# A change to a kernel

A Trainium2 kernel in raw Bass. Each change is traced through the code before it is run; then its result is given, and at the end why.

## The inputs

From the reference program:

~~~python
kernel_name = 'mk_hybrid_d2_jaxref_r8_87a45f'
~~~

The reference program's inputs, by name, type and shape:

~~~text
L0_attn_a_x: float32 [4, 1024, 128]
L0_attn_a_ln_g: float32 [128]
L0_attn_a_ln_b: float32 [128]
L0_attn_a_w_qkv: float32 [128, 384]
L0_attn_a_b_qkv: float32 [384]
L0_attn_a_w_rel: float32 [8, 16]
L0_attn_a_w_out: float32 [128, 128]
L0_attn_a_b_out: float32 [128]
L0_attn_b_rms_w: float32 [128]
L0_attn_b_in_W: float32 [128, 512]
L0_attn_b_in_b: float32 [512]
L0_attn_b_conv_w: float32 [256, 4]
L0_attn_b_conv_b: float32 [256]
L0_attn_b_A_log: float32 [256, 16]
L0_attn_b_dbc_W: float32 [256, 48]
L0_attn_b_dbc_b: float32 [48]
L0_attn_b_dup_W: float32 [16, 256]
L0_attn_b_dup_b: float32 [256]
L0_attn_b_out_W: float32 [256, 128]
L0_attn_b_out_b: float32 [128]
L0_ffn_router_w: float32 [8, 128]
L0_ffn_w13: float32 [8, 128, 512]
L0_ffn_w2: float32 [8, 256, 128]
L1_attn_a_Wq: float32 [128, 128]
L1_attn_a_bq: float32 [128]
L1_attn_a_Wk: float32 [128, 128]
L1_attn_a_bk: float32 [128]
L1_attn_a_Wv: float32 [128, 128]
L1_attn_a_bv: float32 [128]
L1_attn_a_Wg: float32 [128, 3]
L1_attn_a_bg: float32 [3]
L1_attn_a_Wo: float32 [128, 128]
L1_attn_a_bo: float32 [128]
L1_attn_b_q_proj_w: float32 [128, 128]
L1_attn_b_k_proj_w: float32 [128, 128]
L1_attn_b_v_proj_w: float32 [128, 128]
L1_attn_b_b_proj_w: float32 [4, 128]
L1_attn_b_q_conv_w: float32 [128, 4]
L1_attn_b_k_conv_w: float32 [128, 4]
L1_attn_b_v_conv_w: float32 [128, 4]
L1_attn_b_fir_w3: float32 [128, 3]
L1_attn_b_fir_w7: float32 [128, 7]
L1_attn_b_fir_w15: float32 [128, 15]
L1_attn_b_fir_w31: float32 [128, 31]
L1_attn_b_gate_w1: float32 [256, 152]
L1_attn_b_gate_b1: float32 [256]
L1_attn_b_gate_w2: float32 [24, 256]
L1_attn_b_gate_b2: float32 [24]
L1_attn_b_gate_log_temp: float32 [4]
L1_attn_b_alpha_stat: float32 [6]
L1_attn_b_o_norm_w: float32 [32]
L1_attn_b_o_proj_w: float32 [128, 128]
L1_ffn_w1_w: float32 [512, 128]
L1_ffn_w1_s: float32 [512]
L1_ffn_w2_w: float32 [512, 128]
L1_ffn_w2_s: float32 [512]
L1_ffn_h1_w: float32 [512, 512]
L1_ffn_h1_s: float32 [512]
L1_ffn_h2_w: float32 [512, 512]
L1_ffn_h2_s: float32 [512]
L1_ffn_w3_w: float32 [128, 512]
L1_ffn_w3_s: float32 [128]
~~~

## The kernel

This version passes the check below. Parts that the changes do not touch are left out, as marked.

~~~python
from collections import Counter, defaultdict
from contextlib import ExitStack
import itertools
import math
import numpy as np
import concourse.bass as bass
from concourse import mybir
F32 = mybir.dt.float32
BF16 = mybir.dt.bfloat16
F16 = mybir.dt.float16
U32 = mybir.dt.uint32
ALU = mybir.AluOpType
ACT = mybir.ActivationFunctionType
AX_X = mybir.AxisListType.X
P = 128
B, T, D = 4, 1024, 128
TILES = B * T // P
TPB = T // P
BANK = 512
CHUNKS = B * T // BANK
TPC = BANK // P
HALVES = T // BANK
# ... lines 23 to 27 left out
    def one(self):
        self.sent += 1
        return self.sem, 1
    def dma(self):
        self.sent += 16
        return self.sem, 16
    def at(self, n):
        return self.sem, self.base + n
# ... lines 36 to 42 left out
        made = []
# ... lines 44 to 54 left out
    made = 0
# ... lines 56 to 77 left out
        self.slots, self.n, self.over = slots, 0, Counter()
        self.before = [None] * len(slots)
    def take(self, by):
        at = self.n % len(self.slots)
        self.n += 1
        self.over[by] += 1
        earlier, self.before[at] = self.before[at], (by, self.over[by])
# ... lines 85 to 87 left out
        self.slot, self.n, self.earlier, self.over = slot, n, earlier, over
def wait_empty(pe, use, empty):
    if use.earlier:
        by, count = use.earlier
        pe.wait_ge(*empty[by].at(count))
class Banks:
    def __init__(self):
        self.n, self.before = Counter(), {}
# ... lines 96 to 106 left out
        for piece, after in zip(chain, chain[1:]):
            then[piece].append(after)
    for piece, needed in needs.items():
# ... lines 110 to 144 left out
        for begin, which, piece, part in ready:
# ... lines 146 to 155 left out
        _, which, begin, piece, part, filled = min(possible)
# ... lines 157 to 160 left out
        for one in names.split():
# ... lines 162 to 171 left out
        if frees(piece) in taken:
# ... lines 173 to 176 left out
def product_of_halves(pe, out, left, right, first=True, last=True):
    pairs = ((left[0], right[0]), (left[0], right[1]), (left[1], right[0]))
    for i, (a, b) in enumerate(pairs):
        made = pe.matmul(out, a, b, start=first and i == 0, stop=last and i == 2)
    return made
def banks(psum, n, first=0):
    return [psum[:, i, :] for i in range(first, first + n)]
class Norm:
    def __init__(self, net, sbuf, ring, xn, xT, second_eps=None, twice=None, gain=None, shift=None, held=TILES,
                 known=False):
        self.known = int(known)
        self.net, self.ring, self.xn, self.xT = net, ring, xn, xT
        self.second_eps, self.twice, self.gain, self.shift, self.held = second_eps, twice, gain, shift, held
# ... lines 190 to 201 left out
        for half in range(HALVES):
# ... lines 203 to 321 left out
HEADS = 16
# ... lines 323 to 326 left out
GROUP = 4
GROUPS = HEADS // GROUP
# ... lines 329 to 339 left out
        def sbuf(what, shape, dtype=F32):
            return stack.enter_context(nc.sbuf_tensor("attn_" + what, shape, dtype))
# ... lines 342 to 345 left out
        SLOTS = 2
# ... lines 347 to 357 left out
        gain = sbuf("gain", [P, 2])
# ... lines 359 to 362 left out
        ones = sbuf("ones", [1, P])
# ... lines 364 to 367 left out
        xT = sbuf("xT", [P, B * T])
# ... lines 369 to 379 left out
        mixed = sbuf("mixed", [P, 2, BANK])
# ... lines 381 to 385 left out
        xn = weights[:].rearrange("p a h (t d) -> p (a h t) d", d=P)
        norm = Norm(net, sbuf, (), xn, xT, gain=gain[:, 0:1], shift=gain[:, 1:2])
# ... lines 388 to 399 left out
        key_empty, score_empty = {"act": key_act}, {"dve": score_dve, "pe": warmed}
# ... lines 401 to 426 left out
                    yield "assemble", b + 1, 0
            if at == 2 and b + 1 < B and n in (2, 6, 10):
                yield "assemble", b + 1, 1 + n // 4
# ... lines 430 to 443 left out
                    yield "assemble", 0, g
# ... lines 445 to 491 left out
        key_ring, uses = Ring(banks(ps, 3, 4)), {}
        for piece in schedule():
# ... lines 494 to 501 left out
        one = lambda *piece: uses[piece][-1]
# ... lines 503 to 843 left out
EXPERTS, HIDDEN_E = 8, 256
EB = HIDDEN_E // P
def moe_stage(nc, net, name):
    with ExitStack() as stack:
        def sbuf(what, shape, dtype=F32):
            return stack.enter_context(nc.sbuf_tensor(f"{name}_{what}", shape, dtype))
        xn = sbuf("xn", [P, TILES, P])
        xT = sbuf("xT", [P, B * T])
# ... lines 852 to 868 left out
        ps = stack.enter_context(nc.psum_tensor(f"{name}_ps", [P, 8, BANK], F32))
        norm = Norm(net, sbuf, (), xn, xT)
# ... lines 871 to 926 left out
        uses = {}
        for piece in schedule():
# ... lines 929 to 1119 left out
RMS_EPS = 1e-6
# ... lines 1121 to 1139 left out
        chains.append([(what, b) for what in ("moments", "norm_root", "rescale", "apply", "features")])
# ... lines 1141 to 1144 left out
        first = "" if b else "first_"
        chains.append([piece for m in range(CB) for piece in
                       [("softplus", b, m), (first + "delta", b, m)]
                       + [(what, b, m, k) for k in range(2) for what in ("part", first + "rest")]])
# ... lines 1149 to 1178 left out
    for what in ("rates", "decay", "inputs", "scan", "product"):
# ... lines 1180 to 1203 left out
        return None if piece[0] in MAMBA_FILLED_BY.values() else (MAMBA_FILLED_BY.get(piece[0], piece[0]),) + piece[1:]
    return planned(chains, needs, MAMBA_COST, 0.008, {}, MAMBA_TABLE, banks_for, frees)
def mamba_stage(nc, net, known):
    with ExitStack() as stack_of:
        def sbuf(what, shape, dtype=F32):
            return stack_of.enter_context(nc.sbuf_tensor("mamba_" + what, shape, dtype))
        given = {}
        def load(what, shape, dtype=F32):
# ... lines 1212 to 1217 left out
        gain = load("gain", [P, 1])
# ... lines 1219 to 1231 left out
        xT = sbuf("xT", [P, T])
# ... lines 1233 to 1243 left out
        xn = sbuf("xn", [P, TPB, P])
        twice = sbuf("twice", [P, TPB, P])
# ... lines 1246 to 1253 stand in the diff
            "early_loaded loaded begun rates_made act_step dve_step pool_step steps_full steps_act steps_dve first_tapped x1_made "
            "raised logged first_delta first_times first_rested delta_made times_made copied rested "
# ... lines 1256 to 1276 left out
        for piece in order["pe"]:
# ... lines 1278 to 1283 left out
        with nc.Block() as block:
# ... lines 1285 to 1301 left out
                def wait_empty(use):
                    for key, count in use.earlier:
                        pe.wait_ge(*emptied[key].at(count))
# ... lines 1305 to 1378 left out
            def _(act):
# ... lines 1380 to 1415 left out
                def bc(b, i, half):
                    use = steps["bc", b, i, half]
                    _, into, bias, rows = into_of[i]
# ... lines 1419 to 1570 left out
BLOCK, PICKED = 32, 8
BLOCKS = T // BLOCK
# ... lines 1573 to 1575 left out
def sparse_stage(nc, net, known):
    with ExitStack() as stack:
        def sbuf(what, shape, dtype=F32):
            return stack.enter_context(nc.sbuf_tensor("sparse_" + what, shape, dtype))
        def internal(what, shape, dtype=F32):
            return nc.dram_tensor("sp_" + what, shape, dtype, kind="Internal").ap()
        dram = net.dram
        scale = HD ** -0.5
        SLOTS, PEAKS, PIECE = 2, 4, BANK // HD
        scratch = internal("halves", (B, 2, 2, P, T), F16)
        table_k = [internal("table_k%d" % b, (HEADS * BLOCKS, 2 * HD * BLOCK), F16) for b in range(B)]
# ... lines 1587 to 1593 stand in the diff
        gates_dram = internal("gates", (3, B * T))
        given = []
        def load(name, shape, dtype=F32, source=None):
            buffer = sbuf(name, shape, dtype)
            given.append((buffer, dram["s_" + name] if source is None else source))
# ... lines 1599 to 1607 left out
        block_sum = load("block_sum", [P, 32])
# ... lines 1609 to 1622 left out
        xT = sbuf("xT", [P, B * T])
# ... lines 1624 to 1629 left out
        means = sbuf("means", [P, 2, BLOCKS])
        mean_rows = sbuf("mean_rows", [P, 2, HEADS * BLOCKS])
        mean_rows_v = sbuf("mean_rows_v", [P, HEADS * BLOCKS])
        mean_values = sbuf("mean_values", [P, 2, GROUPS, 32])
# ... lines 1634 to 1640 stand in the diff
        score_rows = sbuf("score_rows", [GROUPS, GROUP, BLOCKS])
# ... lines 1642 to 1644 left out
        ones = sbuf("ones", [GROUPS, 1])
# ... lines 1646 to 1652 left out
        under = sbuf("under", [P, HALVES, 3, PIECE])
        gate_rows = sbuf("gate_rows", [P, HALVES, 3, PIECE])
        mixed = sbuf("mixed", [P, HALVES, BANK])
        xn = weights[:].rearrange("p a h (t d) -> p (a h t) d", d=P)
# ... lines 1657 to 1674 stand in the diff
        fill_in = net.signals("fill_in0 fill_in1")
# ... lines 1676 to 1681 left out
        key_empty = {"act": key_act, "dve": key_dve}
        score_empty = {"dve": score_dve}
        columns = lambda half: slice(half * BANK, (half + 1) * BANK)
# ... lines 1685 to 1688 left out
        PER_GROUP = 8
# ... lines 1690 to 1702 stand in the diff
                yield "v", b + 1, 0
# ... lines 1704 to 1750 stand in the diff
            yield None
            yield "split", b
        def among(work, *others):
            work, done = list(work), [0 for _ in others]
            others = [list(other) for other in others]
            for i, piece in enumerate(work):
                yield piece
                for n, other in enumerate(others):
                    while done[n] < (i + 1) * len(other) // len(work):
# ... lines 1760 to 1773 stand in the diff
                yield "assemble_picked", b + 1
# ... lines 1775 to 1793 left out
        places = {(0, 4): 12, (0, 6): 13, (1, 0): 14}
        def schedule():
# ... lines 1796 to 1804 left out
            for i in range(4):
                yield "qk", 0, i
# ... lines 1807 to 1809 left out
                yield "store", 0, n
# ... lines 1811 to 1834 stand in the diff
            def next_score():
                if scores:
                    _, g, half, unit = scores.pop(0)
                    yield "score", g, half, unit
# ... lines 1839 to 1842 left out
                        yield "turn_peaks", *waiting.pop()
# ... lines 1844 to 1850 stand in the diff
                for n in range(PER_GROUP):
# ... lines 1852 to 1885 left out
        key_ring, uses = Ring(banks(ps, 3, 4)), {}
# ... lines 1887 to 1893 stand in the diff
                 "numerators": (key_ring, "act", 2), "project": (score_ring, "dve", 1)}
        for piece in schedule():
# ... lines 1896 to 1898 left out
        one = lambda *piece: uses[piece][-1]
        with nc.Block() as block:
            @block.sync
            def _(sp):
                for n, (buffer, source) in enumerate(given):
                    sp.dma_start(buffer[:], source).then_inc(*(early_loads if n < early else loads).dma())
# ... lines 1905 to 1916 left out
                def table(b):
                    into = table_k[b].rearrange("(k h) (d s t) -> s (h d) k t", h=HEADS, s=2, d=HD)
# ... lines 1919 to 1924 left out
                def assemble(b, n):
                    if b < SLOTS:
                        return
                    slot, into = b % SLOTS, (q_stack, k_stack)[n]
                    sp.wait_ge(*key_full.at(one("exp", GROUPS * (b - SLOTS + 1) - 1, 1, 3, GROUP - 1).n))
                    sp.wait_ge(*stored[n].at(16 * (b + 1)))
                    for i, sides in enumerate(HALF_TERMS):
                        for h in range(GROUP):
# ... lines 1933 to 1959 stand in the diff
                    sp.dma_start(picked_v[b].rearrange("j (h d) t -> h j (d t)", d=HD),
                                 gathered_v[:]).then_inc(*picked_out.dma())
                def choose(b):
                    sp.wait_ge(*picked_out.at(32 * (b + 1)))
                    if b:
                        sp.wait_ge(*key_full.at(one("split", b - 1).n))
                    sp.dma_start(chosen_v[:].rearrange("p (j t) -> p j t", t=BLOCK),
                                 picked_v[b].rearrange("j p t -> p j t")).then_inc(*chosen_in.dma())
                def assemble_picked(b):
# ... lines 1969 to 1985 left out
                def below(b, half):
# ... lines 1987 to 1989 left out
                    for kind in range(2):
                        for h in range(GROUP):
                            at = 32 * h + HD
                            sp.dma_start(below_dram[b, half, kind, :, h, :].unsqueeze(0),
# ... lines 1994 to 2000 stand in the diff
                    sp.dma_start(under[:, half, 0, :], block_inverse[b, half].rearrange(
                        "h (c t) -> (h c) t", t=PIECE)).then_inc(*under_in[half].dma())
                    for k in range(3):
                        sp.dma_start(gate_rows[:, half, k, :], gates_dram[k, tokens(b, half)].rearrange(
                            "(c t) -> c t", t=PIECE).unsqueeze(0).broadcast_to(
                            [HEADS, HD, PIECE])).then_inc(*under_in[half].dma())
                def under_rows(b, half):
# ... lines 2008 to 2011 left out
                    sp.dma_start(under[:, half, 1:3, :], below_dram[b, half].rearrange(
                        "a g h (c t) -> (g h c) a t", t=PIECE)).then_inc(*under_in[half].dma())
# ... lines 2014 to 2018 left out
                def spread(b, half):
                    no = HALVES * b + half
                    sp.wait_ge(*factor_out.at(16 * (no + 1)))
                    if no:
# ... lines 2023 to 2034 stand in the diff
                    if piece in pieces:
                        pieces[piece](*at)
            @block.gpsimd
            def _(pool):
# ... lines 2039 to 2046 left out
                def qk(b, i):
# ... lines 2048 to 2057 left out
                def assemble(b, n):
# ... lines 2059 to 2066 left out
                def fetch(b):
# ... lines 2068 to 2094 left out
            def _(pe):
# ... lines 2096 to 2107 left out
                def qk(b, i):
# ... lines 2109 to 2120 left out
                def lay(b, c):
# ... lines 2122 to 2143 left out
                def block_turn(b, half):
# ... lines 2145 to 2151 left out
                def block_power(b, half, g):
                    use = one("block_power", b, half, g)
                    pe.wait_ge(*key_act.at(one("block_turn", b, half).over))
                    wait_empty(pe, use, key_empty)
                    pe.matmul(use.slot, mean_rows[:, b % 2, tile(g)], q_value[:, b % 2, columns(half)],
                              start=True, stop=False)
# ... lines 2158 to 2175 stand in the diff
                def locate(b):
                    use = one("locate", b)
                    pe.wait_ge(*ranked.at(b + 1))
                    wait_empty(pe, use, key_empty)
                    pe.matmul(use.slot[:, 0:1], top_apart[:].rearrange("g h c j -> g (h c j)"), ones[:],
                              start=True, stop=True).then_inc(*key_full.one())
                def warm(n, *step):
# ... lines 2183 to 2187 left out
                def lay_scores(b):
                    use = one("lay_scores", b)
                    pe.wait_ge(*scored.at(b + 1))
                    wait_empty(pe, use, key_empty)
                    pe.transpose(use.slot[0:GROUPS, 0:P], block_score[:], net.ident[:]).then_inc(*key_full.one())
                def split(b):
# ... lines 2194 to 2228 left out
                def score(g, half, unit):
# ... lines 2230 to 2243 left out
                def pair_of_heads(g, half, s, pair):
# ... lines 2245 to 2266 left out
                    def mask_keys(use):
                        begin = 0 if first else 1
# ... lines 2269 to 2289 left out
                def weigh(g, half, s):
                    b, head, kind = g // GROUPS, GROUP * (g % GROUPS), s // 2
# ... lines 2292 to 2321 left out
                def project(b, half):
# ... lines 2323 to 2325 left out
                    for j in range(TPC):
                        made = pe.matmul(use.slot[:, 0, tile(j)], mixed[:, half, tile(j)], w_out[:],
                                         start=True, stop=True)
# ... lines 2329 to 2336 stand in the diff
                for piece, *at in schedule():
                    if piece in pieces:
                        pieces[piece](*at)
            @block.scalar
            def _(act):
# ... lines 2342 to 2352 left out
                def qk(b, i):
# ... lines 2354 to 2374 left out
                def lay(b, c):
# ... lines 2376 to 2387 left out
                def block_turn(b, half):
                    use = one("block_turn", b, half)
                    act.wait_ge(*key_full.at(use.n))
                    act.copy(block_peak_rows[:, columns(half)], use.slot[0:2 * HEADS, :]).then_inc(*key_act.one())
                def block_power(b, half, g):
                    use = one("block_power", b, half, g)
                    if b >= 2:
                        act.wait_ge(*key_dve.at(one("block_score", b - 2, half, GROUPS - 1).over))
# ... lines 2396 to 2407 stand in the diff
                    act.copy(p_values[:, b, :, :, 0:HD], use.slot[:, 0:SELECTED].rearrange(
                        "p (j h d) -> p j h d", j=SELECTED // P, h=HEADS)).then_inc(*key_act.one())
                def turn_peaks(g, half):
# ... lines 2411 to 2414 left out
                    act.copy(peak_rows[:, at % PEAKS, :], use.slot[0:4 * GROUP, :]).then_inc(*key_act.one())
                def exp(g, half, s, h):
                    use, at = one("exp", g, half, s, h), step_no(g, half, s)
                    begin = P if s == 2 and half == 0 else 0
# ... lines 2419 to 2457 left out
            def _(dve):
                settle = Settled(dve, step)
                norm.begin(dve)
                def normalise_input(b):
                    norm.apply(dve, b)
                    if b == 0:
# ... lines 2464 to 2470 stand in the diff
                        dve.wait_ge(*early_loads.at(16 * early))
                        dve.tensor_scalar(b_qkv[:, 0:1], b_qkv[:, 0:1], scale, None, ALU.mult).then_inc(*begun.one())
# ... lines 2473 to 2490 left out
                def block_peaks(b, i):
                    use = one("block_peak", b, i)
                    dve.wait_ge(*score_full.at(use.n))
                    dve.tensor_reduce(block_peak[:, 2 * i:2 * i + 2, :], use.slot.rearrange(
                        "p j (h k) -> p j h k", k=BLOCKS), AX_X, ALU.max).then_inc(*score_dve.one())
                def block_parts(b):
                    dve.wait_ge(*score_dve.at(one("block_peak", b, 3).over))
                    if b:
                        dve.wait_ge(*key_full.at(one("block_turn", b - 1, 1).n))
                    settle(dve.tensor_scalar(block_peak_parts[:, :, :, 0], block_peak[:], -1.0, None, ALU.mult))
# ... lines 2501 to 2509 stand in the diff
                        dve.wait_ge(*key_full.at(one("block_out", b, half).n))
                    if b and half == g == 0:
                        dve.wait_ge(*scored.at(b))
                    here = powers[:, b % 2, half, g, :]
                    dve.wait_ge(*key_full.at(use.n))
# ... lines 2515 to 2525 stand in the diff
                def rank(b):
                    dve.wait_ge(*key_dve.at(one("lay_scores", b).over))
# ... lines 2528 to 2533 left out
                    if b:
                        dve.wait_ge(*key_full.at(one("locate", b - 1).n))
# ... lines 2536 to 2538 left out
                def locate(b):
# ... lines 2540 to 2545 left out
                def score(g, half, unit):
# ... lines 2547 to 2570 left out
                def project(b, half):
                    use = one("project", b, half)
                    first = b * TPB + half * TPC
                    x = net.residual[:, first:first + TPC, :].rearrange("p t d -> p (t d)")
                    dve.wait_ge(*biased.at(b + 1))
                    dve.wait_ge(*score_full.at(use.n))
# ... lines 2577 to 2583 stand in the diff
                    if piece in pieces:
# ... lines 2585 to 2587 left out
WB = WIDE // P
def ffn_stage(nc, net, name, stored=None):
    with ExitStack() as stack:
        def sbuf(what, shape, dtype=F32):
            return stack.enter_context(nc.sbuf_tensor(f"{name}_{what}", shape, dtype))
        xn = sbuf("xn", [P, TILES, P])
# ... lines 2594 to 2597 left out
        ps = stack.enter_context(nc.psum_tensor(f"{name}_ps", [P, 8, BANK], F32))
        norm = Norm(net, sbuf, (), xn, None)
# ... lines 2600 to 2645 left out
        ring, uses, splits, ended = Ring(banks(ps, 8)), {}, 0, {}
        first_split = {}
        for piece in schedule():
# ... lines 2649 to 2661 left out
        for piece in schedule():
# ... lines 2663 to 2862 left out
KH, KD, KC = 4, 32, 32
# ... lines 2864 to 2953 left out
        for _, _, k, half in scaled:
# ... lines 2955 to 2963 left out
    for no, (b, half) in enumerate(halves):
        before = halves[no - 1] if no else None
        first = ("stat", b, half, 0)
# ... lines 2967 to 2996 left out
        if piece[0] in ("cross", "keep"):
# ... lines 2998 to 3011 left out
def delta_stage(nc, net, known):
    with ExitStack() as stack:
        def sbuf(what, shape, dtype=F32):
            return stack.enter_context(nc.sbuf_tensor("delta_" + what, shape, dtype))
# ... lines 3016 to 3025 left out
        eye = load("eye", [P, KC])
# ... lines 3027 to 3037 left out
        xT = sbuf("xT", [P, B * T])
# ... lines 3039 to 3060 left out
        late = sbuf("late", [P, BANK])
# ... lines 3062 to 3071 left out
        xn = branch[:, 0:4, :].rearrange("p a (t d) -> p (a t) d", d=P)
        norm = Norm(net, sbuf, (), xn, xT, known=known)
# ... lines 3074 to 3083 left out
        columns = lambda half: slice(half * BANK, (half + 1) * BANK)
# ... lines 3085 to 3098 left out
        for piece in order["dve"]:
# ... lines 3100 to 3103 left out
        psum, uses, crosses = Banks(), {}, {}
        all_heads = ps[:, 0:CPT, 0:8 * KC].rearrange("p a (m t n) -> p a m t n", m=2, t=2)
        for piece in order["pe"]:
# ... lines 3107 to 3122 left out
        one = lambda *piece: uses[piece][-1]
# ... lines 3124 to 3170 left out
                def wait_empty(use):
                    for key, count in use.earlier:
                        pe.wait_ge(*emptied[key].at(count))
# ... lines 3174 to 3720 left out
def build_network(nc, dram, stages=STAGES):
    net = Net(nc, dram)
    with ExitStack() as stack:
        def load(name, shape):
            return stack.enter_context(nc.sbuf_tensor("w_" + name, shape, F32))
        net.residual = stack.enter_context(nc.sbuf_tensor("residual", [P, TILES, P], F32))
        net.ident = load("ident", [P, P])
        net.expert_rank = load("expert_rank", [P, EXPERTS])
        net.router = load("router", [P, EXPERTS])
        net.norm_buffers = [load("ln_" + name, shape) for name, shape in (
            ("stats", [P, TILES, 6]), ("moments", [P, TILES, 2]), ("std", [P, TILES]), ("inv", [P, TILES]), ("eps", [P, 2]))]
        net.first_in, net.rest_in = net.signals("first_in rest_in")
# ... lines 3733 to 3764 left out
def layouts(given):
    def flipped(name):
        return np.ascontiguousarray(np.asarray(given[name]).T)
    def columns(name, n=P):
        return np.ascontiguousarray(np.asarray(given[name]).reshape(-1, n).T)
# ... lines 3770 to 3837 left out
def constants():
# ... lines 3839 to 3848 left out
    bf, half = mybir.dt.np(BF16), mybir.dt.np(F16)
# ... lines 3850 to 3852 left out
    select = np.zeros((P, 2, 32), f)
    for h in range(GROUP):
        for d in range(HD):
            select[32 * h + d, 0, HD * h + d] = 1
            select[32 * h + HD, 1, HD * h + d] = 1
    c["head_select"] = select
    c["s_own"] = np.repeat(np.eye(HEADS, dtype=f), HD, 0)
    c["s_block_sum"] = np.kron(np.eye(GROUP, 32), np.ones((BLOCKS, 1))).astype(f)
    spread_peaks = np.zeros((2 * HEADS, GROUPS, P), f)
    for h in range(HEADS):
        spread_peaks[2 * h:2 * h + 2, h // GROUP, 32 * (h % GROUP):32 * (h % GROUP + 1)] = 1
    c["s_peak_spread"] = spread_peaks.astype(half)
    c["s_head_spread"] = np.kron(np.eye(P, HEADS).reshape(P, GROUPS, GROUP), np.ones(BLOCKS)).astype(f)
    head = GROUP * (np.arange(P) // PICKED % GROUPS) + np.arange(P) // 32
    c["s_row_step"] = np.stack([np.full(P, HEADS), head], 1).astype(f)
    i = np.arange(P)
    own_tile = np.where(i[None, :] <= i[:, None], 0.0, MASKED)
    before = np.where(i[None, :] > i[:, None], 0.0, MASKED)
    c["s_mask_q"] = np.stack([np.full((P, P), MASKED), own_tile, before, own_tile], 1).astype(bf)
    c["s_mask_k"] = np.stack([before.T, own_tile.T, before.T, own_tile.T], 1).astype(bf)
# ... lines 3873 to 3913 left out
~~~

## The check

Each version is built for the chip and then run in the instruction-level simulator with its race detector on. The run must end, and the outputs must be finite and agree with the reference within bounds. A version can fail by a data race, a semaphore race, a deadlock, NaN or inf, wrong values, a read of memory that it has not written, or a refusal by the build. The simulator fills memory that was never written with NaN and refuses most reads of bytes that still belong to an earlier tile.

## Change 1, to the kernel above

~~~diff
--- before.py
+++ after.py
@@ -1246,8 +1246,8 @@
         ps = stack_of.enter_context(nc.psum_tensor("mamba_ps", [P, 8, BANK], F32))
         pair = lambda i: ps[:, i:i + 2, :].rearrange("p a t -> p (a t)")
         summed = pair(6)
-        norm = Norm(net, sbuf, (), xn, xT, RMS_EPS, twice, gain[:, 0:1], held=TPB)
-        x = net.residual[:].rearrange("p t d -> p (t d)", known=known)
+        norm = Norm(net, sbuf, (), xn, xT, RMS_EPS, twice, gain[:, 0:1], held=TPB, known=known)
+        x = net.residual[:].rearrange("p t d -> p (t d)")
         (early_loaded, loaded, begun, rates_made, act_step, dve_step, pool_step, steps_full, steps_act, steps_dve, first_tapped, x1_made,
          raised, logged, first_delta, first_times, first_rested, delta_made, times_made, copied, rested,
          drive_made, scanned, product_made, gathered, gated, biased) = net.signals(
@@ -1587,7 +1587,6 @@
         table_v = [internal("table_v%d" % b, (HEADS * BLOCKS, HD * BLOCK)) for b in range(B)]
         picked_k = internal("picked_k", (B, HEADS * PICKED, 2 * HD * BLOCK), F16)
         picked_v = internal("picked_v", (B, PICKED, HEADS * HD, BLOCK))
-        block_below = internal("block_below", (B, HALVES, GROUPS, GROUP, BANK))
         block_inverse = internal("block_inverse", (B, HALVES, HEADS, BANK))
         below_dram = internal("below", (B, HALVES, 2, GROUPS, GROUP, BANK))
         factor_dram = internal("factor", (B, HALVES, 3, HEADS, BANK))
@@ -1634,7 +1633,6 @@
         block_peak = sbuf("block_peak", [P, TPB, HEADS])
         block_peak_parts = sbuf("block_peak_parts", [P, TPB, HEADS, 2], F16)
         block_peak_rows = sbuf("block_peak_rows", [2 * HEADS, T], F16)
-        block_under = sbuf("block_under", [P, HALVES, PIECE])
         factor = sbuf("factor", [P, 3, BANK])
         block_sums = sbuf("block_sums", [P, HALVES, GROUPS])
         block_score = sbuf("block_score", [P, GROUPS])
@@ -1657,18 +1655,17 @@
         gates = weights[:].rearrange("p a h q -> p (a h q)")[0:3, :]
         powers = sums[:].rearrange("p a g (h q) -> p a h g q", h=HALVES)
         compressed = xT[:].rearrange("p (b t) -> p b t", b=B)
-        block_rows = mixed
         block_inverse_rows = factor[:, 0:HALVES, :]
         numerators = q_value[:].rearrange("p h (a q) -> p h a q", a=2)
         ps = stack.enter_context(nc.psum_tensor("sparse_ps", [P, 8, BANK], F32))
         out_acc = ps[:, 7, :]
         norm = Norm(net, sbuf, (), xn, xT, known=known)
         (early_loads, loads, begun, key_full, key_act, key_dve, score_full, score_dve, halved, means_made, gates_out, biased,
-         block_parts_made, block_below_out, block_below_in, block_inverted, block_inverse_out, block_inverse_in,
+         block_parts_made, block_inverse_out,
          scored, ranked, picked_out, chosen_in, table_in, peaks_made, weighed, summed,
          below_out, last_below_out, inverted, factor_out, factor_in, blended, mixed_made, step, pool_step) = net.signals(
             "early_loads loads begun key_full key_act key_dve score_full score_dve halved means_made gates_out biased "
-            "block_parts_made block_below_out block_below_in block_inverted block_inverse_out block_inverse_in "
+            "block_parts_made block_inverse_out "
             "scored ranked picked_out chosen_in table_in peaks_made weighed summed "
             "below_out last_below_out inverted factor_out factor_in blended mixed_made step pool_step")
         (gather_in,) = net.signals("gather_in", unused=True)
@@ -1690,13 +1687,25 @@
         step_no = lambda g, half, s: PER_GROUP * g + 4 * half + s
         sum_no = lambda g, half, kind: 2 * (HALVES * g + half) + kind + 1
         turn_no = lambda g, half: HALVES * g + half
-        def attend_blocks(b):
-            nxt = b + 1 < B
+        def begin_blocks(b):
             for i in range(4):
                 yield "block_peak", b, i
+            yield "block_parts", b
+            yield "mean_turn", b
+            for half in range(HALVES):
+                yield "block_turn", b, half
+        def attend_blocks(b):
+            nxt, scored, picked = b + 1 < B, b >= 1, b >= 2
+            if scored:
+                yield "block_keep", b - 1
+            for g in range(GROUPS):
+                yield "block_power", b, 0, g
                 if nxt:
-                    yield "qk", b + 1, i
-            yield "block_parts", b
+                    yield "qk", b + 1, g
+                if scored:
+                    yield "block_score", b - 1, 0, g
+            if picked:
+                yield "keep_picked", b - 2
             if nxt:
                 for n in range(2):
                     yield "store", b + 1, n
@@ -1704,47 +1713,60 @@
                 yield "v", b + 1, 1
                 yield "table", b + 1
                 yield "means", b + 1
-            for half in range(HALVES):
-                yield "block_turn", b, half
-            if nxt:
-                yield "lay", b + 1, 0
-                yield "lay", b + 1, 1
-            for g in range(GROUPS):
-                yield "block_power", b, 0, g
-            if nxt:
-                yield "mean_turn", b + 1
+            if picked:
+                yield "choose", b - 2
+                if b - 2 < SLOTS:
+                    yield "assemble_picked", b - 2
+            if 1 <= b <= SLOTS:
+                yield "assemble", b - 1, 0
             for g in range(GROUPS):
                 yield "block_power", b, 1, g
-            for half in range(HALVES):
-                yield "block_out", b, half
-        def score_blocks(b):
-            yield "block_below", b, 0
-            yield "block_below", b, 1
-            yield None
-            yield None
-            yield "block_under", b
-            yield None
-            yield None
-            yield "block_invert", b
-            yield "block_keep", b
-            yield "block_inverse_rows", b
-            yield None
-            yield None
-            yield None
+                if nxt and g < 2:
+                    yield "lay", b + 1, g
+            if scored:
+                for g in range(GROUPS):
+                    yield "block_score", b - 1, 1, g
+                yield "sum_scores", b - 1
+            if nxt:
+                yield "block_peak", b + 1, 0
+            if scored:
+                yield "lay_scores", b - 1
+            if nxt:
+                yield "block_peak", b + 1, 1
+            if scored:
+                yield "rank", b - 1
+            yield "block_invert", b, 0
+            yield "block_out", b, 0
+            if nxt:
+                yield "block_peak", b + 1, 2
+                yield "block_peak", b + 1, 3
+            yield "block_out", b, 1
+            if scored:
+                yield "locate", b - 1
+                yield "fetch", b - 1
+            if 1 <= b <= SLOTS:
+                yield "assemble", b - 1, 1
+            if nxt:
+                yield from list(begin_blocks(b + 1))[4:]
+            yield "block_invert", b, 1
+            if picked:
+                yield "split", b - 2
+        def score_last_blocks(b):
             for half in range(HALVES):
                 for g in range(GROUPS):
-                    yield "block_score", b, half, g
-            yield "lay_scores", b
-            yield "rank", b
-            yield "locate", b
-            yield "fetch", b
+                    yield [("block_score", b, half, g)]
+            yield [("sum_scores", b), ("lay_scores", b)]
+            yield [("rank", b)]
+            yield [("locate", b)]
+            yield [("fetch", b)]
+            yield [("keep_picked", b)]
+            yield [("choose", b)]
+            yield [("split", b)]
         def pick_blocks(b):
             yield None
             yield None
             yield "keep_picked", b
             yield "choose", b
-            if b < SLOTS:
-                yield "assemble_picked", b
             yield None
             yield None
             yield None
@@ -1760,14 +1782,14 @@
                         if other[done[n]]:
                             yield other[done[n]]
                         done[n] += 1
-        late = list(score_blocks(B - 1))
-        late, later = late[:-12], late[-12:] + [piece for piece in pick_blocks(B - 1) if piece]
+        later = list(score_last_blocks(B - 1))
         def between(g, n):
             b, at = g // GROUPS, g % GROUPS
             if g == 0 and n < 3:
-                yield from later[4 * n:4 * (n + 1)]
+                for pieces in later[4 * n:4 * (n + 1)]:
+                    yield from pieces
             if (g, n) in places:
-                yield later[places[g, n]]
+                yield from later[places[g, n]]
             if at == 1 and b + 1 < B and b + 1 >= SLOTS and n in (3, 6):
                 yield "assemble", b + 1, n // 6
             if at == 2 and b + 1 < B and b + 1 >= SLOTS and n == 3:
@@ -1811,24 +1833,18 @@
             yield "table", 0
             yield from norm_pieces(1)
             yield "means", 0
-            yield "mean_turn", 0
             yield "lay", 0, 0
             yield "lay", 0, 1
+            begin = list(begin_blocks(0))
             for b in range(2, B):
                 yield "moments", b
                 yield from norm_pieces(b)
+                yield from begin[4 * (b - 2):4 * (b - 1)]
             for c in range(CHUNKS):
                 yield "gate", c
             yield ("keep_gates",)
             for b in range(B):
-                others = [[("warm", 4)] * 8]
-                if b >= 1:
-                    others.append(score_blocks(b - 1))
-                if b >= 2:
-                    others.append(pick_blocks(b - 2))
-                if 1 <= b <= SLOTS:
-                    others.append([("assemble", b - 1, n) for n in range(2)])
-                yield from among(attend_blocks(b), *others)
+                yield from attend_blocks(b)
             scores = [("score", g, half, unit) for g in range(total) for half in range(HALVES)
                       for unit in range(units)]
             waiting = []
@@ -1844,7 +1860,7 @@
                 elif waiting:
                     yield "turn_peaks", *waiting.pop()
             first = [piece for _ in range(units + lead) for piece in (*next_score(), ("warm", 2))]
-            yield from among(first, late, pick_blocks(B - 2))
+            yield from among(first, [("block_keep", B - 1)], pick_blocks(B - 2))
             yield "warm", 10
             pending = None
             for g in range(total):
@@ -1887,7 +1903,7 @@
         takes = {"turn": (key_ring, "act", 2), "gate": (key_ring, "act", 1), "qk": (key_ring, "act", 1),
                  "v": (key_ring, "act", 1), "lay": (key_ring, "act", 1), "mean_turn": (key_ring, "act", 1),
                  "block_peak": (score_ring, "dve", 1), "block_turn": (key_ring, "act", 1),
-                 "block_power": (key_ring, "act", 1), "block_out": (key_ring, "act", 2),
+                 "block_power": (key_ring, "act", 1), "block_out": (key_ring, "act", 1), "block_invert": (key_ring, "dve", 1),
                  "block_score": (key_ring, "dve", 1), "lay_scores": (key_ring, "dve", 1),
                  "locate": (key_ring, "dve", 1), "split": (key_ring, "act", 1), "score": (score_ring, "dve", 1),
                  "turn_peaks": (key_ring, "act", 1), "exp": (key_ring, "act", 1),
@@ -1933,27 +1949,11 @@
                             at = 32 * h + HD * i
                             sp.dma_start(into[at:at + HD, slot], scratch[b, n, sides[n]].rearrange(
                                 "(c h d) t -> h d c t", h=GROUP, d=HD)[h]).then_inc(*stack_in[slot].dma())
-                def block_below_out_of(b, half):
-                    sp.wait_ge(*key_act.at(one("block_out", b, half).over))
+                def block_keep(b):
+                    sp.wait_ge(*key_dve.at(one("block_invert", b, HALVES - 1).over))
                     for g in range(GROUPS):
-                        sp.dma_start(block_below[b, half, g], block_rows[32 * g:32 * g + GROUP, half, :]).then_inc(
-                            *block_below_out.dma())
-                def block_under_in(b):
-                    sp.wait_ge(*block_below_out.at(16 * HALVES * GROUPS * (b + 1)))
-                    if b:
-                        sp.wait_ge(*block_inverse_out.at(16 * b))
-                    sp.dma_start(block_under[:], block_below[b].rearrange(
-                        "a g h (c t) -> (g h c) a t", t=PIECE)).then_inc(*block_below_in.dma())
-                def block_keep(b):
-                    sp.wait_ge(*block_inverted.at(b + 1))
-                    sp.dma_start(block_inverse[b].rearrange("a h (c t) -> (h c) a t", t=PIECE),
-                                 block_under[:]).then_inc(*block_inverse_out.dma())
-                def block_rows_in(b):
-                    sp.wait_ge(*block_inverse_out.at(16 * (b + 1)))
-                    if b:
-                        sp.wait_ge(*key_full.at(one("block_score", b - 1, HALVES - 1, GROUPS - 1).n))
-                    sp.dma_start(block_inverse_rows[0:HEADS], block_inverse[b].rearrange(
-                        "a h t -> h a t")).then_inc(*block_inverse_in.dma())
+                        sp.dma_start(block_inverse[b, :, GROUP * g:GROUP * (g + 1), :].rearrange("a h t -> h a t"),
+                                     block_inverse_rows[32 * g:32 * g + GROUP]).then_inc(*block_inverse_out.dma())
                 def keep_picked(b):
                     sp.wait_ge(*gather_in.at(32 * (b + 1)))
                     sp.dma_start(picked_k[b], gathered_k[:]).then_inc(*picked_out.dma())
@@ -1994,7 +1994,7 @@
                                          sums[at:at + 1, kind, :, columns(half)]).then_inc(*below_out.dma())
                 def gates_in(b, half):
                     no = HALVES * b + half
-                    sp.wait_ge(*block_inverse_out.at(16 * (b + 1)))
+                    sp.wait_ge(*block_inverse_out.at(16 * GROUPS * (b + 1)))
                     sp.wait_ge(*gates_out.at(16))
                     if b:
                         sp.wait_ge(*factor_out.at(16 * (no - 1)))
@@ -2023,12 +2023,12 @@
                         sp.wait_ge(*mixed_made.at(no))
                     else:
                         sp.wait_ge(*key_full.at(one("block_score", B - 1, HALVES - 1, GROUPS - 1).n))
+                        sp.wait_ge(*block_inverse_out.at(16 * GROUPS * B))
                     for k in range(3):
                         sp.dma_start(factor[:, k, :], factor_dram[b, half, k].unsqueeze(1).broadcast_to(
                             [HEADS, HD, BANK])).then_inc(*factor_in.dma())
                 pieces = {"fill": fill, "keep_gates": keep_gates, "store": store, "table": table, "assemble": assemble,
-                          "block_below": block_below_out_of, "block_under": block_under_in, "block_keep": block_keep,
-                          "block_inverse_rows": block_rows_in, "keep_picked": keep_picked, "choose": choose,
+                          "block_keep": block_keep, "keep_picked": keep_picked, "choose": choose,
                           "assemble_picked": assemble_picked, "turn_peaks": show_peaks, "below": below,
                           "gates_in": gates_in, "under": under_rows, "keep": keep, "spread": spread}
                 for piece, *at in schedule():
@@ -2158,18 +2158,25 @@
                     pe.matmul(use.slot, peak_spread[:, g, :], block_peak_rows[:, columns(half)], start=False,
                               stop=True).then_inc(*key_full.one())
                 def block_output(b, half):
+                    use = one("block_out", b, half)
                     pe.wait_ge(*key_act.at(one("block_power", b, half, GROUPS - 1).over))
                     pe.wait_ge(*key_act.at(one("mean_turn", b).over))
-                    for what, use in enumerate(uses["block_out", b, half]):
-                        wait_empty(pe, use, key_empty)
-                        for g in range(GROUPS):
-                            made = pe.matmul(use.slot[32 * g:32 * (g + 1), :],
-                                             block_sum[:] if what else mean_values[:, b % 2, g, :],
-                                             powers[:, b % 2, half, g, :], start=True, stop=True)
-                        made.then_inc(*key_full.one())
+                    wait_empty(pe, use, key_empty)
+                    for g in range(GROUPS):
+                        made = pe.matmul(use.slot[32 * g:32 * (g + 1), :], mean_values[:, b % 2, g, :],
+                                         powers[:, b % 2, half, g, :], start=True, stop=True)
+                    made.then_inc(*key_full.one())
+                def block_invert(b, half):
+                    use = one("block_invert", b, half)
+                    pe.wait_ge(*key_act.at(one("block_power", b, half, GROUPS - 1).over))
+                    wait_empty(pe, use, key_empty)
+                    for g in range(GROUPS):
+                        made = pe.matmul(use.slot[32 * g:32 * (g + 1), :], block_sum[:], powers[:, b % 2, half, g, :],
+                                         start=True, stop=True)
+                    made.then_inc(*key_full.one())
                 def score_of_blocks(b, half, g):
                     use = one("block_score", b, half, g)
-                    pe.wait_ge(*block_inverse_in.at(16 * (b + 1)))
+                    pe.wait_ge(*key_dve.at(one("block_invert", b, half).over))
                     wait_empty(pe, use, key_empty)
                     pe.matmul(use.slot, head_spread[:, g, :], block_inverse_rows[:, half, :],
                               start=True, stop=True).then_inc(*key_full.one())
@@ -2329,8 +2336,8 @@
                     made.then_inc(*score_full.one())
                 pieces = {"turn": turn, "gate": gate, "qk": qk, "v": v, "lay": lay, "mean_turn": block_means,
                           "block_peak": block_peaks, "block_turn": block_turn, "block_power": block_power,
-                          "block_out": block_output, "block_score": score_of_blocks, "lay_scores": lay_scores,
-                          "locate": locate, "warm": warm, "split": split, "score": score,
+                          "block_out": block_output, "block_invert": block_invert, "block_score": score_of_blocks,
+                          "lay_scores": lay_scores, "locate": locate, "warm": warm, "split": split, "score": score,
                           "turn_peaks": turn_peaks, "pair": pair_of_heads, "weigh": weigh, "numerators": make_numerators,
                           "project": project}
                 pe.wait_ge(*begun.at(1))
@@ -2396,12 +2403,9 @@
                     act.wait_ge(*key_full.at(use.n))
                     act.activation(powers[:, b % 2, half, g, :], use.slot, ACT.Exp).then_inc(*key_act.one())
                 def block_output(b, half):
-                    into = compressed[:, b, columns(half)], block_rows[:, half, :]
-                    if b:
-                        act.wait_ge(*block_below_out.at(16 * GROUPS * HALVES * b))
-                    for buffer, use in zip(into, uses["block_out", b, half]):
-                        act.wait_ge(*key_full.at(use.n))
-                        act.copy(buffer, use.slot).then_inc(*key_act.one())
+                    use = one("block_out", b, half)
+                    act.wait_ge(*key_full.at(use.n))
+                    act.copy(compressed[:, b, columns(half)], use.slot).then_inc(*key_act.one())
                 def split(b):
                     use = one("split", b)
                     act.wait_ge(*key_full.at(use.n))
@@ -2464,7 +2468,6 @@
                         dve.tensor_copy(ident_bf[:], net.ident[:])
                         dve.tensor_copy(ident_half[:], net.ident[:])
                         dve.memset(ones[:], 1.0)
-                        dve.memset(block_inverse_rows, 0.0)
                         dve.memset(values[:, :, :, :, HD], 1.0)
                         dve.memset(p_values[:, :, :, :, HD], 1.0)
                         dve.memset(out_acc, 0.0).then_inc(*begun.one())
@@ -2501,9 +2504,13 @@
                     dve.scalar_tensor_tensor(block_peak_parts[:, :, :, 1], block_peak[:], -1.0,
                                              block_peak_parts[:, :, :, 0], ALU.mult,
                                              ALU.subtract).then_inc(*block_parts_made.one())
-                def block_invert(b):
-                    dve.wait_ge(*block_below_in.at(16 * (b + 1)))
-                    dve.reciprocal(block_under[:], block_under[:]).then_inc(*block_inverted.one())
+                def block_invert(b, half):
+                    use = one("block_invert", b, half)
+                    if b:
+                        dve.wait_ge(*key_full.at(one("block_score", b - 1, HALVES - 1, GROUPS - 1).n))
+                        dve.wait_ge(*block_inverse_out.at(16 * GROUPS * b))
+                    dve.wait_ge(*key_full.at(use.n))
+                    dve.reciprocal(block_inverse_rows[:, half, :], use.slot).then_inc(*key_dve.one())
                 def score_of_blocks(b, half, g):
                     use, last = one("block_score", b, half, g), (half, g) == (HALVES - 1, GROUPS - 1)
                     if g == 0:
@@ -2515,11 +2522,12 @@
                     made = dve.scalar_tensor_tensor(here, here, 1.0, use.slot, ALU.mult, ALU.mult,
                                                     accum_out=block_sums[:, half, g:g + 1])
                     made.then_inc(*key_dve.one())
-                def lay_scores(b):
-                    use = one("lay_scores", b)
+                def sum_scores(b):
                     dve.wait_ge(*key_dve.at(one("block_score", b, HALVES - 1, GROUPS - 1).over))
                     dve.tensor_tensor(block_score[:], block_sums[:, 0, :], block_sums[:, 1, :],
                                       ALU.add).then_inc(*scored.one())
+                def lay_scores(b):
+                    use = one("lay_scores", b)
                     dve.wait_ge(*key_full.at(use.n))
                     dve.tensor_copy(score_rows[:].rearrange("g h k -> g (h k)"),
                                     use.slot[0:GROUPS, 0:P]).then_inc(*key_dve.one())
@@ -2577,7 +2585,7 @@
                     dve.tensor_tensor(x, use.slot[:, 0, :], x, ALU.add).then_inc(*score_dve.one())
                 pieces = {"moments": lambda b: norm.take_moments(dve, b) if b >= norm.known else None, "norm": normalise_input,
                           "means": block_means, "block_peak": block_peaks, "block_parts": block_parts,
-                          "block_invert": block_invert, "block_score": score_of_blocks, "lay_scores": lay_scores,
+                          "block_invert": block_invert, "block_score": score_of_blocks, "lay_scores": lay_scores, "sum_scores": sum_scores,
                           "rank": rank, "locate": locate, "score": score, "invert": invert, "blend": blend,
                           "project": project}
                 for piece, *at in schedule():
~~~

### Trace

1. The diff, hunk by hunk.
- Mamba: `known=known` moves from the `rearrange` of `x` to `Norm(...)`.
- Sparse buffers: DRAM `block_below`, SBUF `block_under` and the alias `block_rows` go.
- Sparse signals: `block_below_out`, `block_below_in`, `block_inverted` and `block_inverse_in` go.
- Schedule: `begin_blocks`, `attend_blocks` and `score_last_blocks` replace the interleaving; `later` becomes a list of lists; `block_keep B-1` stays in the first scores.
- Ring: `block_out` takes one key bank (act), `block_invert` takes one key bank (dve).
- sync: `block_keep` becomes four DMAs from `block_inverse_rows[32 * g:32 * g + GROUP]`; `gates_in` and `spread` wait for multiples of 16*GROUPS.
- tensor: `block_output` makes only the values; the new `block_invert` makes the sums; `score_of_blocks` waits on `key_dve`.
- scalar: `block_output` has one copy.
- vector: `dve.memset(block_inverse_rows, 0.0)` goes; `block_invert` is a reciprocal of a whole PSUM bank; `sum_scores` is split from `lay_scores`.

2. Mamba. Does `known=known` on the Norm skip moments that nobody made? `self.known = int(known)` is printed, but its use inside Norm and in the mamba pieces is left out. The item stays undecided and carries little weight.

3. `later` and `places`. The list holds eight scores (0..7), `sum_scores`+`lay_scores` (8), `rank` (9), `locate` (10), `fetch` (11), `keep_picked` (12), `choose` (13), `split` (14). For g = 0, n = 0,1,2 emit 0..11, and `places` names 12, 13, 14. Every piece is issued once, in dependency order.

4. `begin_blocks(0)` has 4+1+1+2 = 8 pieces. The loop b = 2, 3 emits `begin[0:4]` and `begin[4:8]`. For later batches the four peaks are yielded singly and `[4:]` gives parts, mean turn and two turns. `mean_turn 0` follows `means 0`, and `mean_turn b+1` follows `means b+1`. No piece is missing or doubled.

5. Can the new order deadlock? On vector in batch b = 1: scores (0, 0, g), `means`, scores (0, 1, g), `sum_scores`, a peak, `lay_scores`, a peak, `rank`, `block_invert(1, 0)`. The last waits for `block_inverse_out.at(64)`. SP reaches `block_keep(0)` as the first piece of that batch; its own wait is the `key_dve` of `block_invert(0, 1)`, the end of batch 0. Four DMAs give 64. For b = 3 the need is 192, from three keeps, and `block_keep 2` again heads the batch. `block_invert(b, 1)` stands after `block_turn(b+1, 1)` on PE, which needs `block_parts(b+1)`; vector issues that before `block_invert(b, 1)`. No cycle appears in the printed waits.

6. Is `block_inverse_rows` overwritten too soon? `block_invert(b, half)` waits for the last `block_score(b-1)` matmul on `key_full` and for the keep DMAs. Both readers are covered. The last batch hands `factor` to `spread`, which waits for that `block_score` and for `block_inverse_out.at(16 * GROUPS * B)` = 256. Closed.

7. `powers` is rewritten in place by `block_score(b)`. Could PE still read it for `block_invert(b, 1)`? The score's own `key_full.at(use.n)` comes from a later matmul, and the Trainium skill's TensorE page says matmuls start and complete in program order. The reads are finished. `block_score[:]` is rewritten only after `key_full` of the previous `lay_scores`. Both close.

8. Operands of the new PE and DVE pair. Output is `use.slot[32 * g:32 * (g + 1), :]`, starts 0, 32, 64, 96, N = 512 fp32 in one bank; the four groups are separate quadrants, each with `start=True`. `dve.reciprocal(block_inverse_rows[:, half, :], use.slot)` has one fp32 PSUM input and an SBUF output of [128, 512]. Legal.

9. What values are in that bank? `block_sum` is `np.kron(np.eye(GROUP, 32), np.ones((BLOCKS, 1)))`, shape (128, 32). Column j for j = 0..3 has ones at rows 32j..32j+31. Columns 4..31 are all zero, since `np.eye(4, 32)` has only four ones. With finite `powers` the matmul puts the sum of head 4g+h at partition 32g+h, and exactly 0.0 at partitions 32g+4..32g+31. So 112 of 128 partitions hold zero.

10. The reciprocal covers all 128 partitions, with no slice. 1/0.0 is inf, so `block_inverse_rows` has inf at partitions 4..31, 36..63, 68..95 and 100..127. Earlier only four rows per group were sent through DRAM to `block_inverse_rows[0:HEADS]`, and the removed memset kept the rest at zero.

11. Does the reader avoid those rows? `pe.matmul(use.slot, head_spread[:, g, :], block_inverse_rows[:, half, :], ...)` contracts over all 128 partitions. `s_head_spread` is `np.kron(np.eye(P, HEADS).reshape(P, GROUPS, GROUP), np.ones(BLOCKS))`, and the diff does not touch it. Its row r is nonzero only for r < 16, for head r. For g = 0 the rows 4..127 have weight 0, and 0 * inf is NaN. For g = 1 rows 4..7 have weight 1 on inf as well. Every output element is NaN.

12. Even without inf the mapping is wrong: row 4 would have to be head 4, but head 4 now lies at partition 32. The row constant still describes the compact layout. This is a second fault, hidden behind the first.

13. Where does it go? `dve.scalar_tensor_tensor(here, here, 1.0, use.slot, ALU.mult, ALU.mult, accum_out=...)` makes `block_sums` NaN, `sum_scores` makes `block_score` NaN, and it passes to `rank`, `locate` and the fetch. The inf itself already exists at `block_invert(0, 0)` in batch 0, before any gather with a bad index.

14. Remaining places. The keep DMAs read only rows 32g..32g+3, finite and in head order 4g+h, so `block_inverse` in DRAM is right. `compressed` is written by one copy; its removed wait guarded `block_rows`, now gone. `mixed` loses only that alias. Nothing here adds a fault.

15. Weighing. No race, cycle or illegal operand shows in the printed lines, and the mamba argument cannot be judged. The reciprocal of structurally zero rows, followed by a full 128-row contraction against an unchanged `s_head_spread`, is certain on every schedule and comes early in the sparse stage. The forecast is inf, then NaN; wrong head placement ranks behind it.

Verdict before the run: it produces NaN or inf (chance of passing: 3 in 100).

### Result

The version produced NaN or inf.

~~~text
NonfiniteError: sparse_factor has 57344 nonfinite elements, 87.5%
~~~

## Trying a fix

Steps 9 to 12 found it. One written half of `sparse_factor` is 128 x 512 = 65536 elements; 112 x 512 = 57344, or 87.5%, are reciprocals of the zero columns of `s_block_sum`. Both constants need mending: nonzero sums in every column, and `s_head_spread` rows at 32g+h.

~~~diff
--- before.py
+++ after.py
@@ -3866,10 +3866,10 @@
     c["head_select"] = select
     c["s_own"] = np.repeat(np.eye(HEADS, dtype=f), HD, 0)
-    c["s_block_sum"] = np.kron(np.eye(GROUP, 32), np.ones((BLOCKS, 1))).astype(f)
+    c["s_block_sum"] = np.kron(np.tile(np.eye(GROUP), (1, 32 // GROUP)), np.ones((BLOCKS, 1))).astype(f)
     spread_peaks = np.zeros((2 * HEADS, GROUPS, P), f)
     for h in range(HEADS):
         spread_peaks[2 * h:2 * h + 2, h // GROUP, 32 * (h % GROUP):32 * (h % GROUP + 1)] = 1
     c["s_peak_spread"] = spread_peaks.astype(half)
-    c["s_head_spread"] = np.kron(np.eye(P, HEADS).reshape(P, GROUPS, GROUP), np.ones(BLOCKS)).astype(f)
+    c["s_head_spread"] = np.kron(np.eye(P).reshape(P, GROUPS, 32)[:, :, 0:GROUP], np.ones(BLOCKS)).astype(f)
     head = GROUP * (np.arange(P) // PICKED % GROUPS) + np.arange(P) // 32
     c["s_row_step"] = np.stack([np.full(P, HEADS), head], 1).astype(f)
~~~

Column j of `s_block_sum` now sums head j % 4, so all 128 rows are finite and rows 32g..32g+3 keep their values. `s_head_spread` keeps its shape and picks row 32g+h for head 4g+h; the other finite rows get weight zero. No instruction or wait changes. The remaining risk is a race or value fault in the new schedule that the first error hid, or a left-out second use of either constant; both look unlikely. Chance of passing: 85 in 100.

The patched version passed the check.

The run confirms the two constants together; neither was tested alone, and the patched version was not run on a chip. The patch cures the fault and gives up nothing of the change: the new schedule, the reciprocal straight from PSUM and the removed buffers all stay. No wait is added. That neither constant has a second use in left-out lines was a guess, which the pass supports but does not show.

## Why change 1 failed

The deciding rule is arithmetic in the code: 1/0 is inf, and a matmul contracts over all the rows of its operands, here 128, so a weight of 0 does not hide an inf.

Before the change, the DMAs took only `block_rows[32 * g:32 * g + GROUP, half, :]` ahead of the reciprocal, and the memset held the other rows of `block_inverse_rows` at 0.

A chip would be harmed too: with the old `s_head_spread`, heads 4 to 15 take rows that hold none of their sums, whatever 1/0 gives (not run).

The trace in hindsight. Steps 9 and 10 decided it, and they hold: the spare partitions are structurally zero and the reciprocal has no slice. Step 13 placed the first inf at `block_invert(0, 0)`; the message fits one half but does not name the piece.

The wrong head mapping of step 12 follows from the printed constants, though no run showed it alone; the patched version moves each head's row to where its sum lies. Step 2 rested on left-out lines. The patched version keeps the mamba edit and the new schedule, so neither the doubt of step 2 nor the cycle sought in step 5 fails in the simulator.

To carry over. When a change drops a DMA that compacted rows and computes on the whole PSUM bank instead, work out what the constant matrices put in every padding row before a reciprocal. Then check that the consumer's selection matrix matches the new row layout.
